# A change to a kernel

A Trainium2 kernel in raw Bass. Each change is traced through the code before it is run; then its result is given, and at the end why.

## The kernel

This version passes the check below. Parts that the changes do not touch are left out, as marked.

~~~python
import concourse.bass as bass
from concourse import mybir
from contextlib import ExitStack
def vit_tower(nc, x0, x1, x2, w0t, w1t, w2t, b012, wft, bf, idx0, idx1, idx2, w_qkv, w_out, b_out, ln_g, ln_b,
              wrt, ew1, eb1, ew2, eb2, c_ident, c_tri, c_interp1, c_interp2, c_iota, out):
    fp32, bf16, i32, u32 = mybir.dt.float32, mybir.dt.bfloat16, mybir.dt.int32, mybir.dt.uint32
    ALU, ACT, AX = mybir.AluOpType, mybir.ActivationFunctionType, mybir.AxisListType
    ds = bass.ds
    P = 128
    B, T, E = out.shape
    TT = T // P
    NT = B * TT
    GP = 16
    C0, C1, C2 = (a.shape[1] // B for a in (x0, x1, x2))
    T1, T2 = idx1.shape[0] // GP, idx2.shape[0] // GP
    EM = w0t.shape[1]
    KH = E // 2
    HD, HEADS = 16, E // 16
    U, HU = 4, HEADS // 4
    HH = HEADS // 2
    G, GU = HEADS // 4, 4
    TURN, READY = (1, 0, 3, 2), (2, 4, 4)
    NPART = 3
    QPART, KPART = (0, 1, 2, 0, 1, 0), (0, 0, 0, 1, 1, 2)
    KS = len(QPART) * HD
    KM = KS + NPART
    X0, X1, X2 = GP * C0, GP * C1, GP * C2
# ... lines 28 to 35 stand in the diff
    TOPK = 2
    PAIRS = TOPK * NT
    NTILE = PAIRS + NE - 1
    SEEN = 11
    NEARLY = 15
    assert TOPK * TT * SEEN - (NE - 1) >= NEARLY and NEARLY % 3 == 0
    NREST = NTILE - NEARLY
    LATE = NTILE - 3 * NE // 8
    AHEAD = 2
    NLANE, BY3, SHIFT = NREST // 4, 171, 9
    assert all(n * BY3 >> SHIFT == n // 3 for n in range(P))
    SEG = P + NT * P
    RW, PR = E + 16, 16
    OFF = 2 * NT * P + P + 2 * P * PR
# ... lines 50 to 57 stand in the diff
    assert NK * RT == E and NK == 3
    NW = 3
    NTOK, FIRST = NT * P, NT * P + P
    bias_d = nc.dram_tensor("expert_biases", (NE, P, FC + E), fp32).ap()
    pair_d = nc.dram_tensor("pair_rows", (2 * OFF, E), fp32).ap()
    ctx = ExitStack()
    with ctx:
        def sb(name, shape, dt=fp32):
            return ctx.enter_context(nc.sbuf_tensor(name, shape, dt))
        def ps(name, shape):
            return ctx.enter_context(nc.psum_tensor(name, shape, fp32))
        def sem(name):
            return ctx.enter_context(nc.semaphore(name))
        ident = sb("ident", [P, P])
        ident16 = sb("ident16", [P, P], bf16)
        tri = sb("tri", [P, P])
        tri16 = sb("tri16", [P, P], bf16)
        ones16 = sb("ones16", [P, P], bf16)
        ones = sb("ones", [P, P])
        mhalf = sb("mhalf", [P, TT])
        epsc = sb("epsc", [P, TT])
# ... lines 79 to 85 stand in the diff
        bf_b = sb("bf_b", [P, E])
        wT = sb("wT", [EM, X2 + X1 + X0])
        w1f = sb("w1f", [KH, NX1, E])
        w0f = sb("w0f", [P, E])
        hbias = sb("hbias", [P, E])
        HF = P // 2
        hl = [sb(f"hl{p}", [P, T]) for p in range(2)]
        LV1 = [slice(p * HF, p * HF + T1) for p in range(2)]
        LV0 = [slice((1 - p) * HF, (1 - p) * HF + X0) for p in range(2)]
        LV2 = [slice((1 - p) * HF + X0, (1 - p) * HF + X0 + T2) for p in range(2)]
        wqkv = sb("wqkv", [KH, 2, 3 * E])
        wo = sb("wo", [KH + 1, 2, E])
        wr = sb("wr", [KH, 2, NE])
        lng_b = sb("lng_b", [P, E])
        lnb_b = sb("lnb_b", [P, E])
        i0 = sb("i0", [P, TT, GP], i32)
        i1 = sb("i1", [P, T1 * GP // P], i32)
        i2 = sb("i2", [P, T2 * GP // P], i32)
        n_shared, n_pixels = 17800, 5840
        shared = sb("shared", [P, n_shared])
        pixels = sb("pixels", [P, n_pixels])
        def carve(memory, size):
            at = [0]
            def part(shape, dt=fp32):
                n = 1
                for d in shape[1:]:
                    n *= d
                if dt == bf16:
                    n //= 2
                a = memory[0:shape[0], at[0]:at[0] + n]
                at[0] += n
                assert at[0] <= size
                if dt != fp32:
                    a = a.bitcast(dt)
                names = "abcd"[:len(shape) - 1]
                if len(shape) == 2:
                    return a
                return a.rearrange(f"p ({' '.join(names)}) -> p {' '.join(names)}",
                                   **dict(zip(names[1:], shape[2:])))
            return part
        early_pixels = carve(pixels, n_pixels)
# ... lines 127 to 133 stand in the diff
        st1 = sb("st1", [P, TT, 6])
        mv1 = sb("mv1", [P, TT, 2])
        rs1 = sb("rs1", [P, TT])
        var1 = sb("var1", [P, TT])
        xn1 = sb("xn1", [P, TT, E])
        early = carve(shared, n_shared)
# ... lines 140 to 147 stand in the diff
        qs.append(early([KM, HEADS, T], bf16))
        ks.append(early([KM, HEADS, T], bf16))
        pT = early([P, HEADS, 2 * T])
        N_QK1 = NPART * QC * T // 2 + QC * T + HEADS * T
        N_X2 = B // B2 * (2 * X2 + E) + 2 * TOPK * TT + 2 * PR
        v = [sb(f"v{p}", [P, TT, HEADS, 2 * HD]) for p in range(2)]
        negmax = sb("negmax", [P, TT, HEADS])
        nmr = sb("nmr", [P, 2, TT, HH])
        nm = sb("nm", [P, 2, TT, NPART, HH], bf16)
        nmT = sb("nmT", [NPART * HH, 2, T], bf16)
        x1T_ = [sb("x1T", [KH, 2, T])]
        LIVE = 2 * T + TT * (2 * NE + 16 + TOPK) + TT * NE // 2 + TOPK * TT * (2 * NE + 1)
        over_x2 = carve(shared, N_QK1 + N_X2)
        over_x2([P, N_QK1 + N_X2 - LIVE])
        x1T_.append(over_x2([KH, 2, T]))
        lm = over_x2([P, TT, NE + 8])
        ls = over_x2([P, TT, NE + TOPK])
        ix = over_x2([P, TT, 8], u32)
        hot = over_x2([P, TOPK, TT, NE])
        cnt = over_x2([P, TT, NE], bf16)
        prod = over_x2([P, TOPK, TT, NE])
# ... lines 169 to 179 stand in the diff
        onT = sb("onT", [KH + 1, 2 * T])
        yb = sb("yb", [P, TT, E])
        st2 = sb("st2", [P, TT, 6])
        mv2 = sb("mv2", [P, TT, 2])
        rs2 = sb("rs2", [P, TT])
        var2 = sb("var2", [P, TT])
        yn = sb("yn", [P, TT, E])
        yg = sb("yg", [P, TT, E])
        yl = sb("yl", [P, TT, E])
        st3 = sb("st3", [P, TT, 6])
        mv3 = sb("mv3", [P, TT, 2])
        rs3 = sb("rs3", [P, TT])
        var3 = sb("var3", [P, TT])
        xr = [sb(f"xr{p}", [P, TT, TOPK, RW]) for p in range(2)]
        padt = sb("padt", [P, PR, RW])
        x2T = sb("x2T", [KH, 2 * T])
# ... lines 196 to 207 left out
        b1r = sb("b1r", [NE, FF])
        b1T = sb("b1T", [P, NE, FC])
# ... lines 210 to 220 left out
        late = carve(pixels, n_pixels)
# ... lines 222 to 250 left out
        under_q0 = carve(shared, N_QK1 + N_X2 - LIVE)
        w1h = [under_q0([P, NK, FF // 2]) for w in range(NW)]
        w2b = [under_q0([P, FC, E]) for w in range(NW)]
        bias = [under_q0([P, FC + E]) for w in range(NW)]
        CT, NC = 4, NT // 4
        over_q1 = carve(shared, n_shared)
# ... lines 257 to 261 left out
        pair = [part[0:NC], part[NC:2 * NC]]
        BK = ps("BK", [P, 8, 512])
        S, ST, M0, M1 = BK[:, 0:HU, :], BK[:, HU:2 * HU, :], BK[:, 6, :], BK[:, 7, :]
        def own_bank(n, which):
            return which == 1 and isinstance(n, int) and n == 0
        H = [[BK[:, b + c // HC, c % HC * P:(c % HC + 1) * P] for c in range(FC)] for b in (0, 6, 4)]
        LO, HI = slice(0, RT), slice(RT, P)
        XT = BK[:, 2:4, 0:P].rearrange("p h (s t) -> p h s t", s=2)
        Y = [BK[:, 4 + h, 0:E] for h in range(2)]
        def hidden(t):
            if t < NEARLY:
                return H[2 if t == 1 else 0]
            return H[(t - NEARLY + 1) % 2]
        names = ("ld_const ld_fold ld_idx0 ld_idx1 ld_idx2 ga0 ga1 ga2 dve_init pool_init act_xs "
                 "pe_xT pe_h pe_x1T pe_q pe_k pe_v pe_s pe_nmT pe_st pe_pv "
# ... lines 277 to 283 stand in the diff
                 "out_done dve_lane st_bias m_b0 m_b1 m_b2 r_hot").split()
        s = {n: sem(n) for n in names}
        N_QK = 16 * (NPART + len(KPART))
        n_fold, n_const = 16 * 9, 16 * 13
        block = ctx.enter_context(nc.Block())
        LAST, DEFER = B - 1, 3
        def over_images(eng, step, low, high, first, drain=None):
            def present(i):
                return lambda d: 0 <= i + d < B
            def everywhere(d):
                return True
            for i in range(-high, first):
                step(i, i % 2, present(i))
            with eng.Fori(1, B // 2 - 2) as k:
                step(2 * k + first - 2, first % 2, everywhere)
# ... lines 299 to 310 left out
        def moe_loads(sp):
# ... lines 312 to 314 left out
            def rows(t):
# ... lines 316 to 346 left out
            rows(0)
            rows(1)
# ... lines 349 to 351 left out
            rows(2)
# ... lines 353 to 356 left out
            rows(3)
# ... lines 358 to 379 left out
            for c in range(NC):
                for k, row in ((0, 0), (1, FIRST)):
                    sp.dma_start(pair[k][c], pair_d[row:row + NTOK, :].rearrange("(p t) e -> p t e", t=NT)
# ... lines 383 to 412 left out
        def t_up(pe, t):
# ... lines 414 to 419 left out
            for c in range(HC):
                for k in range(NK):
                    for h, rows in enumerate((LO, HI)):
                        last = nc.tensor.matmul(hidden(t)[h * HC + c], w1h[w][rows, (k + h) % NK, c * P:(c + 1) * P],
                                                xtT[p][rows, k, :], start=(c == 0 and k == 0), stop=(k == NK - 1),
                                                skip_group_check=True)
            last.then_inc(s["m_s1"], 1)
        def t_down(pe, t):
# ... lines 428 to 431 left out
            if t >= LATE:
                nc.tensor.matmul(Y[0], ident[:, :], bias[w][:, FC:FC + E], start=True, stop=False)
                for c in range(FC):
                    last = nc.tensor.matmul(Y[0], hT[p][:, c * P:(c + 1) * P], w2b[w][:, c, :],
                                            start=False, stop=(c == FC - 1))
                last.then_inc(s["m_s2"], 1)
                return
            for c in range(FC):
                for h, rows in enumerate((LO, HI)):
                    last = nc.tensor.matmul(Y[h], hT[p][rows, c * P:(c + 1) * P], w2b[w][rows, c, :],
                                            start=(c == 0), stop=(c == FC - 1))
# ... lines 443 to 454 left out
        def t_gelu(act, t):
# ... lines 456 to 460 left out
            for c in range(FC):
                last = nc.scalar.activation(hT[p][:, c * P:(c + 1) * P], hidden(t)[c], ACT.Gelu, bias=bias[w][:, c:c + 1])
            last.then_inc(s["m_gelu"], 1)
        def late_across(act, t):
# ... lines 465 to 468 left out
            nc.scalar.activation(xtT[p][:, 0:2, :].rearrange("p s (h t) -> p s h t", h=2),
                                 XT[:, :, :, :].rearrange("p h s t -> p s h t"), ACT.Copy)
            nc.scalar.activation(xtT[p][LO, 2, :].rearrange("p (h t) -> p h t", h=2), XT[HI, :, 1, :], ACT.Copy)
            nc.scalar.activation(xtT[p][HI, 2, :].rearrange("p (h t) -> p h t", h=2), XT[LO, :, 0, :], ACT.Copy) \
                .then_inc(s["m_xT"], 1)
        def late_copied(act, t):
# ... lines 475 to 477 left out
            nc.scalar.activation(ysum[r][:, :], Y[0], ACT.Copy).then_inc(s["m_y"], 1)
# ... lines 479 to 515 left out
        def running(dve, first, a, b):
# ... lines 517 to 521 left out
            assert sh == NE == 2 * PAD
# ... lines 523 to 604 left out
        def t_biased(dve, t):
# ... lines 606 to 609 left out
            then(dve, V.tensor_tensor(ysum[r][:, :], Y[0], bias[w][:, FC:FC + E], ALU.add))
            V.tensor_tensor(ysum[r][:, :], Y[1], ysum[r][:, :], ALU.add).then_inc(s["m_y"], 1)
        def moe_vector(dve):
# ... lines 613 to 628 left out
            dve.wait_ge(s["pool_r"], B)
            dve.wait_ge(s["r_hot"], 2)
            for c in range(NC):
                dve.wait_ge(s[f"ld_p{c}"], 32)
                at = range(c * CT, (c + 1) * CT)
                for t in at:
                    last = V.scalar_tensor_tensor(hr[:, t, :], pair[0][c][:, t - c * CT, :], r_gate[0][:, t:t + 1],
# ... lines 636 to 638 left out
                for t in at:
                    last = V.scalar_tensor_tensor(hr[:, t, :], pair[1][c][:, t - c * CT, :], r_gate[1][:, t:t + 1],
# ... lines 641 to 644 left out
            nc.gpsimd.indirect_dma_start(pair_d, bass.IndirectOffsetOnAxis(t_dst[:, t:t + 1], 0),
                                         ysum[t % NB][:, :], None).then_inc(s[f"m_sc{t % NB}"], 16)
        def t_fetch(pool, t):
            if t == NEARLY:
                pool.wait_ge(s["r_tab"], 1)
                for p in range(2):
                    pool.wait_ge(s[f"st_id{p}"], 16 * TOPK * TT * B // 2 + 16)
            pool.wait_ge(s["m_xT"], t - NB + 1)
            at = pool.value_load(rowi[0:1, t:t + 1], min_val=0, max_val=NE * SEG + P * PR - P)
            nc.gpsimd.dma_start(xt[t % NB][:, :], slot_d[ds(at, P), :]).then_inc(s[f"m_f{t % NB}"], 16)
        def moe_gpsimd(pool):
            for t in range(NEARLY - 5, NTILE):
                if t + 5 < NTILE:
                    t_fetch(pool, t + 5)
                t_place(pool, t)
# ... lines 660 to 666 stand in the diff
                (w2s[:, :, :], w2t.rearrange("(c p) e -> p c e", p=P)),
                (w1s[:, :, :], w1t.rearrange("(c p) e -> p c e", p=KH)),
                (w0s[:, :], w0t),
                (wf[:, :, :], wft.rearrange("(l e) n -> e l n", l=3)),
                *((bcol[:, l:l + 1], b012[l * EM:(l + 1) * EM, :]) for l in range(3)),
                (b1r[:, :], eb1),
            ]
            for dst, src in fold_inputs:
                sp.dma_start(dst, src).then_inc(s["ld_fold"], 16)
            before_rows = [
                (bf_b[:, :], bf.rearrange("a n -> (a n)").partition_broadcast(P)),
                *((hl[p][LV2[p], :], c_interp2) for p in range(2)), *((hl[p][LV1[p], :], c_interp1) for p in range(2)),
            ]
            behind_rows = [
                (wqkv[:, :, :], w_qkv.rearrange("(c p) n -> p c n", p=KH)),
                (tri[:, :], c_tri), (iota[:, :], c_iota),
                (wo[0:KH, :, :], w_out.rearrange("(c p) n -> p c n", p=KH)),
                (wo[KH:KH + 1, 1, :], b_out.rearrange("(a n) -> a n", a=1)),
                (wr[:, :, :], wrt.rearrange("(c p) n -> p c n", p=KH)),
# ... lines 686 to 711 left out
                    return
                at = 0
                for nq in range(NPART, 0, -1):
                    sp.dma_start(qs[p][at * HD:(at + nq) * HD, :, :],
                                 src[0:nq].rearrange("b (d h) t -> b d h t", d=HD)).then_inc(s[f"ld_qk{p}"], 16)
                    at += nq
            def step(i, p, on):
                q = 1 - p
                if on(1):
                    st_qk(i + 1, q, 0)
                    st_qk(i + 1, q, 1)
                    ld_qk(i + 1, q, 0)
                if on(0):
                    a_mx(i, p, 0)
                if on(1):
# ... lines 727 to 750 stand in the diff
            over_images(sp, step, 0, 1, 3)
            moe_loads(sp)
        @block.tensor
        def _(pe):
            pe.wait_ge(s["ld_fold"], n_fold)
            def transpose(dst, src, n):
# ... lines 757 to 810 stand in the diff
                pe.wait_ge(s["act_o1"], B // 4)
                pe.wait_ge(s["dve_wf"], 2)
                pe.wait_ge(s["ld_o2"], 32)
            def keep(n):
                for _ in range(n):
                    nc.tensor.matmul(ST[:, 0, 0:E], ident[:, :], lng_b[:, :], start=True, stop=True)
            def f_xT(n):
                for c in range(TT):
                    last = transpose(M0[0:X0, c * P:(c + 1) * P], xs0[:, c, :, :].rearrange("p g c -> p (g c)"), P)
                last.then_inc(s["pe_xT"], 1)
            def f_h(n, p):
                pe.wait_ge(s["act_xT"], n + 1)
                for c in range(TT):
                    last = nc.tensor.matmul(M0[:, c * E:(c + 1) * E], hl[p][:, c * P:(c + 1) * P],
                                            hrow[:, ds(n, 1), :].rearrange("p a e -> p (a e)"), start=True, stop=True)
                last.then_inc(s["pe_h"], 1)
            def f_x1T(n):
                pe.wait_ge(s["dve_x1"], n + 1)
                for c in range(2):
                    for t in range(TT):
                        last = transpose(M0[0:KH, (c * TT + t) * P:(c * TT + t + 1) * P],
                                         xn1[:, t, c * KH:(c + 1) * KH], P)
# ... lines 833 to 893 left out
            def b_onT(j, dst=M1):
                pe.wait_ge(s["dve_on"], TT * j + TT)
                for c in range(2):
                    for t in range(TT):
                        f = on[:, t, :, :].rearrange("p h d -> p (h d)")
                        last = transpose(dst[0:KH, (c * TT + t) * P:(c * TT + t + 1) * P],
                                         f[:, c * KH:(c + 1) * KH], P)
                last.then_inc(s["pe_onT"], 1)
            def b_y(j):
                pe.wait_ge(s["act_onT"], j + 1)
                for t in range(TT):
                    for c in range(2):
                        last = nc.tensor.matmul(M1[:, t * E:(t + 1) * E],
                                                onT[0:KH + c, (c * TT + t) * P:(c * TT + t + 1) * P], wo[0:KH + c, c, :],
                                                start=(c == 0), stop=(c == 1))
                last.then_inc(s["pe_yat"], 1)
            def b_x2T(j, dst=M1):
                pe.wait_ge(s["dve_x2"], j + 1)
                for c in range(2):
                    for t in range(TT):
                        last = transpose(dst[0:KH, (c * TT + t) * P:(c * TT + t + 1) * P],
                                         x2c[:, t, c * KH:(c + 1) * KH], P)
# ... lines 916 to 1039 left out
            def drain():
# ... lines 1041 to 1061 left out
                a_pv(j, p, 1, BK[:, HU + 1, :])
                a_pv(j, p, 2, BK[:, HU + 2, :])
# ... lines 1064 to 1112 left out
                t_down(pe, 9)
                t_up(pe, 11)
                t_rows(pe, 12)
                t_down(pe, 10)
                for t in range(12, NEARLY):
                    t_up(pe, t)
                    t_rows(pe, t + 1)
                    t_down(pe, t - 1)
            fold()
            level2()
            level1()
            pe.wait_ge(s["ld_const"], n_const)
            pe.wait_ge(s["dve_init"], 4)
            over_images(pe, step, -3, 3, 3, drain)
            moe_tensor(pe)
# ... lines 1128 to 1158 stand in the diff
                wait_prev(act, s["pe_h"], n - 1)
                nc.scalar.activation(hl[p][LV0[p], :], M0[0:X0, 0:T], ACT.Copy).then_inc(s["act_xT"], 1)
            def f_x1T(n, p):
                act.wait_ge(s["pe_x1T"], n + 1)
                wait_prev(act, s["pe_v"], n - 1)
                nc.scalar.activation(x1T_[p][:, :, :].rearrange("p c t -> p (c t)"), M0[0:KH, :], ACT.Copy) \
                    .then_inc(s["act_x1T"], 1)
            def f_qk(n, p, which, ready, done):
                act.wait_ge(ready, n + 1)
                wait_prev(act, s[f"st_q{'B' if which else 'A'}{1 - p}"], (16 if which else 48) * half(n + 1, 1 - p))
                part = qk[:, 0, STAGE[which], :]
                src = M1 if own_bank(n, which) else M0
                nc.scalar.activation(part, src[:, 0:part.shape[1] * T].rearrange("p (c t) -> p c t", t=T), ACT.Copy) \
                    .then_inc(done, 1)
            def f_qk2(n, which, ready, done):
                act.wait_ge(ready, n + 1)
                c = STAGE[which]
                nc.scalar.activation(qk[:, 1, c, :], qkr[:, c, :], ACT.Copy).then_inc(done, 1)
            def f_v(n, p):
                act.wait_ge(s["pe_v"], n + 1)
                wait_prev(act, s["pe_pv"], G * (n - 1))
                nc.scalar.activation(v[p][:, :, :, 0:HD],
                                     M0[:, 0:TT * E].rearrange("p (t h d) -> p t h d", t=TT, d=HD), ACT.Copy) \
                    .then_inc(s["act_v"], 1)
            def a_nmT(i, v):
                act.wait_ge(s["pe_nmT"], 2 * i + v + 1)
                wait_prev(act, s[f"ld_mx{v}"], 16 * i)
                nc.scalar.activation(nmT[:, v, :], M1[0:NPART * HH, 0:T], ACT.Copy).then_inc(s["act_nmT"], 1)
# ... lines 1187 to 1192 left out
            def a_oT(i, u, src=M1):
# ... lines 1194 to 1196 left out
                nc.scalar.activation(oT[:, u, :], src[:, 0:T], ACT.Copy).then_inc(s["act_oT"], 1)
            def b_onT(j, src=M1):
                act.wait_ge(s["pe_onT"], j + 1)
                wait_prev(act, s["pe_yat"], j)
                nc.scalar.activation(onT[0:KH, :], src[0:KH, :], ACT.Copy).then_inc(s["act_onT"], 1)
            def b_x2T(j, src=M1):
                act.wait_ge(s["pe_x2T"], j + 1)
                wait_prev(act, s["pe_lg"], j)
                nc.scalar.activation(x2T[:, :], src[0:KH, :], ACT.Copy).then_inc(s["act_x2T"], 1)
            def f_xs(n):
                wait_prev(act, s["pe_xT"], n)
                nc.scalar.activation(xs0[:, :, :, :].rearrange("p t g c -> p (t g) c"),
                                     g0[:, :, :, ds(n * C0, C0)].rearrange("p t g c -> p (t g) c"), ACT.Copy) \
                    .then_inc(s["act_xs"], 1)
            def f_h(n):
                act.wait_ge(s["pe_h"], n + 1)
                nc.scalar.activation(hr[:, ds(TT * n, TT), :], M0[:, 0:TT * E].rearrange("p (t e) -> p t e", e=E), ACT.Copy) \
                    .then_inc(s["act_h"], 1)
            def b_yb(j):
                act.wait_ge(s["pe_yat"], j + 1)
                wait_prev(act, s["dve_yn"], j)
                nc.scalar.activation(yb[:, :, :], M1[:, 0:TT * E].rearrange("p (t e) -> p t e", e=E), ACT.Copy) \
# ... lines 1219 to 1222 left out
            def b_xc(j, p):
                act.wait_ge(s[f"st_id{p}"], 16 * TOPK * TT * half(j, p) + 16)
                act.wait_ge(s["dve_x2"], j + 1)
                nc.scalar.activation(xr[p][:, :, :, 0:E], x2c[:, :, :].unsqueeze(2).to_broadcast([P, TT, TOPK, E]), ACT.Copy) \
# ... lines 1227 to 1271 left out
            def drain():
# ... lines 1273 to 1285 left out
                a_oT(j, 1, BK[:, HU + 1, :])
                a_oT(j, 2, BK[:, HU + 2, :])
# ... lines 1288 to 1311 left out
            act.wait_ge(s["ga0"], 16 * TT * GP)
# ... lines 1313 to 1315 left out
        def _(dve):
# ... lines 1317 to 1320 left out
            nc.vector.memset(onT[KH:KH + 1, :], 1.0)
# ... lines 1322 to 1325 left out
            for l in range(3):
                last = nc.vector.tensor_scalar(brep[:, l, :], ones[0:EM, :], bcol[:, l:l + 1], None, ALU.mult)
            last.then_inc(s["dve_b"], 1)
# ... lines 1329 to 1351 left out
            def lanes():
                made = [0]
                def then(ins):
                    made[0] += 1
                    ins.then_inc(s["dve_lane"], 1)
                    dve.wait_ge(s["dve_lane"], made[0])
                third, rest, at, tail, off = lane
                V = nc.vector
                dve.wait_ge(s["dve_init"], 5)
                then(V.tensor_scalar(lane_i[0][:, :], pid[:, :], float(BY3), None, ALU.mult))
                then(V.tensor_scalar(lane_i[1][:, :], lane_i[0][:, :], SHIFT, None, ALU.arith_shift_right))
                then(V.tensor_copy(third[:, :], lane_i[1][:, :]))
                then(V.scalar_tensor_tensor(rest[:, :], third[:, :], -3.0, pid[:, :], ALU.mult, ALU.add))
                then(V.scalar_tensor_tensor(at[:, :], rest[:, :], float(NLANE), third[:, :], ALU.mult, ALU.add))
# ... lines 1366 to 1389 stand in the diff
                for t in range(TT):
                    last = nc.vector.bn_stats(st[:, t, :], src(t))
                last.then_inc(done_st, 1)
                apart(dve)
                dve.wait_ge(done_st, n + 1)
                for t in range(TT):
                    last = nc.vector.bn_aggr(mv[:, t, :], st[:, t, :])
                last.then_inc(done_mv, 1)
            def normalize(dst, src, mv, rs):
                for t in range(TT):
                    last = nc.vector.tensor_scalar(dst(t), src(t), mv[:, t, 0:1], rs[:, t:t + 1],
                                                   ALU.subtract, ALU.mult)
                return last
            def f_hst(n):
# ... lines 1404 to 1413 left out
            def f_qk(n, which, ready, done):
# ... lines 1415 to 1418 left out
                nc.vector.scalar_tensor_tensor(qkr[:, c, :], src[:, 0:part.shape[1] * T].rearrange("p (c t) -> p c t", t=T),
# ... lines 1420 to 1441 left out
            def b_yn(j):
                dve.wait_ge(s["pool_rs2"], j + 1)
                wait_prev(dve, s["pool_h2"], j)
                normalize(lambda t: yn[:, t, :], lambda t: yb[:, t, :], mv2, rs2).then_inc(s["dve_yn"], 1)
            def b_stats(j):
                apart(dve)
                dve.wait_ge(s["pool_h2"], j + 1)
# ... lines 1449 to 1451 left out
            def b_x2(j):
                dve.wait_ge(s["pool_rs3"], j + 1)
                wait_prev(dve, s["pool_r"], j)
# ... lines 1455 to 1552 left out
            def ln_own(j):
                hj = hr[:, TT * j:TT * j + TT, :]
                dve.wait_ge(s["dve_yn"], j + 1)
                dve.wait_ge(s["pool_h2"], j)
# ... lines 1557 to 1640 left out
        def _(pool):
            nc.gpsimd.memset(mhalf[:, :], -0.5)
            nc.gpsimd.memset(epsc[:, :], EPS).then_inc(s["pool_init"], 1)
            nc.gpsimd.iota(pid_i[:, :], [[1, 1]], base=0, channel_multiplier=1).then_inc(s["pool_init"], 1)
            for p in range(2):
                for k in range(TOPK):
                    last = nc.gpsimd.iota(vid_i[:, p, k, :], [[1, TT]], base=k * FIRST + TT * (p - 2),
                                          channel_multiplier=NT)
            last.then_inc(s["pool_init"], 1)
            for p in range(2):
                last = nc.gpsimd.iota(pad_i[:, p, :], [[1, PR]], base=FIRST + NTOK + p * P * PR, channel_multiplier=PR)
            last.then_inc(s["pool_init"], 1)
            nc.gpsimd.iota(place_i[:, :], [[1, NEARLY // 3], [NEARLY // 3, 3]], base=0, channel_multiplier=0) \
                .then_inc(s["pool_init"], 1)
            nc.gpsimd.memset(cum[:, :, :, :], 1.0).then_inc(s["pool_init"], 1)
            pool.wait_ge(s["ld_idx2"], 16)
# ... lines 1657 to 1663 stand in the diff
            pool.wait_ge(s["ld_idx0"], 16)
# ... lines 1665 to 1683 stand in the diff
            pool.wait_ge(s["dve_init"], 5)
            nc.gpsimd.dma_start(slot_d[0:NE * SEG, :].rearrange("(e s) c -> e s c", e=NE)[:, 0:P, :]
                                .rearrange("e (b r) c -> e b (r c)", r=PR),
                                padt[:, :, :].rearrange("p r c -> p (r c)")).then_inc(s["st_id0"], 16)
            nc.gpsimd.dma_start(slot_d[NE * SEG:NE * SEG + P * PR, :].rearrange("(p r) c -> p (r c)", r=PR),
                                padt2[:, :, :].rearrange("p r c -> p (r c)")).then_inc(s["st_id1"], 16)
            def rsqrt(rs, mv, var, ready, free, added, done, n):
                pool.wait_ge(ready, n + 1)
                wait_prev(pool, free, n)
                nc.gpsimd.tensor_tensor(var[:, :], mv[:, :, 1], epsc[:, :], ALU.add).then_inc(added, 1)
                pool.wait_ge(added, n + 1)
                nc.gpsimd.tensor_tensor(rs[:, :], var[:, :], mhalf[:, :], ALU.pow).then_inc(done, 1)
            def f_qk3(n, which, ready, done):
                pool.wait_ge(ready, n + 1)
# ... lines 1698 to 1712 left out
            def ln(j):
                hj = hr[:, ds(TT * j, TT), :]
                pool.wait_ge(s["dve_yn"], j + 1)
                nc.gpsimd.tensor_tensor(yg[:, :, :], yn[:, :, :], lng_b[:, :].unsqueeze(1).to_broadcast([P, TT, E]),
                                        ALU.mult).then_inc(s["pool_ln"], 1)
                pool.wait_ge(s["pool_ln"], 2 * j + 1)
                nc.gpsimd.tensor_tensor(yl[:, :, :], yg[:, :, :], lnb_b[:, :].unsqueeze(1).to_broadcast([P, TT, E]),
                                        ALU.add).then_inc(s["pool_ln"], 1)
                pool.wait_ge(s["pool_ln"], 2 * j + 2)
                nc.gpsimd.tensor_tensor(hj, hj, yl[:, :, :], ALU.add).then_inc(s["pool_h2"], 1)
                apart(pool)
                pool.wait_ge(s["pool_h2"], j + 1)
            def res(j):
# ... lines 1726 to 1728 left out
                nc.gpsimd.tensor_tensor(hj, hj, x2c[:, :, :], ALU.add).then_inc(s["pool_r"], 1)
# ... lines 1730 to 1739 left out
            def step(i, p, on):
                if on(1):
                    f_qk3(i + 1, 0, s["act_q2"], s["pool_q3"])
                if on(-3):
                    rsqrt(rs3, mv3, var3, s["dve_mv3"], s["dve_x2"], s["pool_var3"], s["pool_rs3"], i - 3)
# ... lines 1745 to 1755 left out
                if on(-2):
                    rsqrt(rs2, mv2, var2, s["dve_mv2"], s["dve_yn"], s["pool_var2"], s["pool_rs2"], i - 2)
                if on(2):
                    rsqrt(rs1, mv1, var1, s["dve_mv1"], s["dve_x1"], s["pool_var1"], s["pool_rs1"], i + 2)
# ... lines 1760 to 1767 left out
            def rs2_(j):
                rsqrt(rs2, mv2, var2, s["dve_mv2"], s["dve_yn"], s["pool_var2"], s["pool_rs2"], j)
            def rs3_(j):
                rsqrt(rs3, mv3, var3, s["dve_mv3"], s["dve_x2"], s["pool_var3"], s["pool_rs3"], j)
# ... lines 1772 to 1834 left out
def kernel(**inputs):
# ... lines 1836 to 1841 left out
    B, C, H, _ = x.shape
    T, P = 256, 128
# ... lines 1844 to 1850 left out
    arrays = {
        "x0": patches(1), "x1": patches(2), "x2": patches(4),
# ... lines 1853 to 1855 left out
        "idx0": a[k + "idx0"], "idx1": a[k + "idx1"], "idx2": a[k + "idx2"],
# ... lines 1857 to 1860 left out
        "c_interp1": _interpolation(a[k + "idx1"].size // 16, T),
        "c_interp2": _interpolation(a[k + "idx2"].size // 16, T),
# ... lines 1863 to 1866 left out
    args = [nc.dram_tensor(n, v.shape, mybir.dt.from_np(v.dtype), kind="ExternalInput").ap()
            for n, v in arrays.items()]
    args.append(nc.dram_tensor("out", (B, T, 192), mybir.dt.float32, kind="ExternalOutput").ap())
# ... lines 1870 to 1872 left out
~~~

## The check

Each version is built for the chip and then run in the instruction-level simulator with its race detector on. The run must end, and the outputs must be finite and agree with the reference within bounds. A version can fail by a data race, a semaphore race, a deadlock, NaN or inf, wrong values, a read of memory that it has not written, or a refusal by the build. The simulator fills memory that was never written with NaN and refuses most reads of bytes that still belong to an earlier tile. The race detector takes semaphore waits and drains, with what follows from them, as order. Queue order serves between TensorE's matmuls and transposes, except in the row-tile case below; on another engine it does not order a compute instruction's write after an earlier compute instruction's read, whatever the distance. It also counts as data races, when nothing orders them, two engines on one PSUM bank and 32-partition quadrant, reads included; two matmuls from different row tiles of one tiling mode into one bank and quadrant; and two Pool instructions in which different Q7 cores both read or both write the same 16 partitions, the cores being counted from each operand's start partition. A wait on an engine's compute instruction covers its earlier compute instructions. Most reads of SBUF or PSUM bytes last written under another tensor's name are refused, padding included.

## Change 1, to the kernel above

~~~diff
--- before.py
+++ after.py
@@ -28,8 +28,9 @@
     QC = 2 * E // P
     STAGE = (slice(0, 2), slice(2, QC))
     RUNS = {0: ((0, 0, P), (1, 0, E - P), (1, E - P, P)), 1: ((2, 0, P),)}
-    NX1, NX2 = X1 // KH, X2 // P
+    NX1, NX2 = X1 // KH, X2 // KH
     G1, B2 = GP // NX1, P // T2
+    assert T2 * NX2 == P and T1 * NX1 == P and NX2 * (T2 * GP // P) == GP and G1 == T1 * GP // P
     assert X0 + T2 + T1 == P
     NE, _, FF = ew1.shape
     FC = FF // P
@@ -50,8 +51,6 @@
     EPS = 1e-5
     SCALE = 1.0 / HD ** 0.5
     slot_d = nc.dram_tensor("slot_rows", (NE * SEG + P * PR, RW), fp32).ap()
-    g1_d = nc.dram_tensor("level1_patches", (idx1.shape[0], x1.shape[1]), fp32).ap()
-    g2_d = nc.dram_tensor("level2_patches", (B, idx2.shape[0], C2), fp32).ap()
     o2_d = nc.dram_tensor("level2_rows", (B * T2, E), fp32).ap()
     qk_d = nc.dram_tensor("qk_parts", (2, 2, NPART, E, T), bf16).ap()
     RT, HC, NK = P // 2, FC // 2, 2 * E // P
@@ -79,7 +78,7 @@
         warm = sb("warm", [P, 1])
         w0s = sb("w0s", [X0, EM])
         w1s = sb("w1s", [KH, NX1, EM])
-        w2s = sb("w2s", [P, NX2, EM])
+        w2s = sb("w2s", [P, X2 // P, EM])
         wf = sb("wf", [EM, 3, E])
         bcol = sb("bcol", [EM, 3])
         brep = sb("brep", [EM, 3, P])
@@ -127,7 +126,6 @@
         g2 = early_pixels([P, T2 * GP // P, B * C2])
         g1r = early_pixels([P, T1 * GP // P, B * C1])
         g0 = early_pixels([P, TT, GP, B * C0])
-        g1 = carve(pixels, n_pixels)([T1, GP, B * C1])
         hrow = carve(pixels, n_pixels)([P, B, E])
         xs0 = sb("xs0", [P, TT, GP, C0])
         hr = sb("hr", [P, NT, E])
@@ -140,8 +138,8 @@
         qk = early([P, NPART, QC, T], bf16)
         qkr = early([P, QC, T])
         qs, ks = [early([KM, HEADS, T], bf16)], [early([KM, HEADS, T], bf16)]
-        x2r = early([P, B // B2, X2])
-        x2Ts = early([P, B // B2, NX2, P])
+        x2Ts = early([KH, B * T2, NX2])
+        early([P, 2 * B // B2 * X2 - B * T2 * NX2])
         o2s = early([P, B // B2, E])
         vid_i = early([P, 2, TOPK, TT], i32)
         pad_i = early([P, 2, PR], i32)
@@ -169,11 +167,11 @@
         rks = over_x2([P, TOPK, TT])
         under_qs = carve(shared, n_shared)
         under_qs([P, N_QK1 + N_X2])
-        g1t = under_qs([P, B // 2, X1])
-        under_qs([P, B // 2, X1])
+        g2t = under_qs([P, B, KH])
+        x1Ts = under_qs([KH, B // 2, NX1, P])
+        g1t = under_qs([P, B, KH])
         padt2 = under_qs([P, PR, RW])
-        x1Ts = under_qs([KH, B // 2, NX1, P])
-        w2f = sb("w2f", [P, NX2, E])
+        w2f = sb("w2f", [KH, NX2, E])
         oT = sb("oT", [P, G, T])
         rden = sb("rden", [P, TT, HEADS])
         on = sb("on", [P, TT, HEADS, HD])
@@ -277,7 +275,7 @@
                  "pe_oT pe_onT pe_yat pe_x2T pe_lg act_xT act_x1T act_q act_k act_nmT act_exp "
                  "act_oT act_onT act_x2T dve_max pool_nmp pool_nm dve_on dve_rden act_h dve_st1 dve_mv1 dve_x1 dve_q dve_k pool_q3 pool_k3 act_q2 act_k2 act_v "
                  "act_yb dve_st2 dve_mv2 dve_yn dve_st3 dve_mv3 dve_x2 dve_lg dve_pick dve_ls dve_cnt dve_pr dve_adr act_ex pe_rk act_xc dve_ln pool_vid st_id0 st_id1 pool_rs1 pool_rs2 pool_rs3 "
-                 "pe_wT act_wT pe_wf act_wf dve_wf dve_g1 dve_b pe_x2T_ act_x2T_ pe_o2 dve_o2 st_o2 ld_x2 ld_o2 pe_x1T_ act_x1T_ pe_o1 act_o1 st_g2 st_g1 ld_g1 st_qA0 st_qA1 st_qB0 st_qB1 ld_qk0 ld_qk1 ld_mx0 ld_mx1 pool_var1 pool_var2 pool_var3 pool_ln pool_h2 pool_r "
+                 "pe_wT act_wT pe_wf act_wf dve_wf act_g2 dve_g1 dve_b pe_x2T_ act_x2T_ pe_o2 dve_o2 st_o2 ld_o2 pe_x1T_ act_x1T_ pe_o1 act_o1 st_qA0 st_qA1 st_qB0 st_qB1 ld_qk0 ld_qk1 ld_mx0 ld_mx1 pool_var1 pool_var2 pool_var3 pool_ln pool_h2 pool_r "
                  "r_dve r_diagd pe_row pe_tot r_tab r_early "
                  "m_x0 m_x1 m_x2 m_x3 m_wa0 m_wa1 m_wa2 m_wb0 m_wb1 m_wb2 m_f0 m_f1 m_f2 m_f3 m_tr m_xT m_s1 m_gelu m_s2 m_y "
                  "m_sc0 m_sc1 m_sc2 m_sc3 ld_p0 ld_p1 ld_p2 ld_p3 ld_p4 ld_p5 ld_p6 ld_p7 c_first c_out "
@@ -660,7 +658,9 @@
         @block.sync
         def _(sp):
             sp.dma_start(i2[:, :], idx2.rearrange("(p c) -> p c", p=P)).then_inc(s["ld_idx2"], 16)
-            sp.dma_start(i1[:, :], idx1.rearrange("(p c) -> p c", p=P)).then_inc(s["ld_idx1"], 16)
+            for c in range(NX1):
+                sp.dma_start(i1[c * T1:(c + 1) * T1, :], idx1.rearrange("(t h g) -> h t g", h=NX1, g=G1)[c]) \
+                    .then_inc(s["ld_idx1"], 16)
             sp.dma_start(i0[:, :, :], idx0.rearrange("(c p g) -> p c g", c=TT, g=GP)).then_inc(s["ld_idx0"], 16)
             fold_inputs = [
                 (ident[:, :], c_ident),
@@ -727,24 +727,11 @@
                     ld_qk(i + 1, q, 1)
                 if on(0):
                     a_mx(i, p, 1)
-            by_image = g2_d.rearrange("b (p c) n -> c p b n", p=P)
-            rows = g2_d.rearrange("(k b) (t g) n -> k (b t) (g n)", b=B2, g=GP)
-            sp.wait_ge(s["ga2"], 16 * (T2 * GP // P))
-            for c in range(T2 * GP // P):
-                sp.dma_start(by_image[c], g2[:, c, :].rearrange("p (b n) -> p b n", n=C2)).then_inc(s["st_g2"], 16)
             for dst, src in behind_rows:
                 sp.dma_start(dst, src).then_inc(s["ld_const"], 16)
-            sp.wait_ge(s["st_g2"], 16 * (T2 * GP // P))
-            for k in range(B // B2):
-                sp.dma_start(x2r[:, k, :], rows[k]).then_inc(s["ld_x2"], 16)
-            sp.wait_ge(s["ga1"], 16 * (T1 * GP // P))
-            sp.dma_start(g1_d.rearrange("(p c) n -> p c n", p=P), g1r[:, :, :]).then_inc(s["st_g1"], 16)
-            sp.wait_ge(s["st_g1"], 16)
-            sp.dma_start(g1[:, :, :], g1_d.rearrange("(t g) n -> t g n", g=GP)).then_inc(s["ld_g1"], 16)
             sp.wait_ge(s["dve_o2"], 1)
             sp.dma_start(o2_d.rearrange("(k q) e -> q k e", q=P), o2s[:, :, :]).then_inc(s["st_o2"], 16)
             sp.wait_ge(s["st_o2"], 16)
-            sp.wait_ge(s["dve_g1"], 1)
             for p in range(2):
                 sp.dma_start(hrow[LV2[p], p::2, :], o2_d.rearrange("(k a t) e -> a t k e", a=2, t=T2)[p]) \
                     .then_inc(s["ld_o2"], 16)
@@ -757,54 +744,54 @@
                 return nc.tensor.matmul(dst, src, ident[0:n, 0:n], start=True, stop=True, is_transpose=True)
             def fold():
                 flat = BK[:, 0:2, :].rearrange("p b n -> p (b n)")
-                for c in range(NX2):
+                for c in range(X2 // P):
                     transpose(flat[0:EM, c * P:(c + 1) * P], w2s[:, c, :], P)
                 for c in range(NX1):
                     transpose(flat[0:EM, X2 + c * KH:X2 + (c + 1) * KH], w1s[:, c, :], KH)
                 transpose(flat[0:EM, X2 + X1:X2 + X1 + X0], w0s[:, :], X0).then_inc(s["pe_wT"], 1)
                 pe.wait_ge(s["act_wT"], 1)
                 for c in range(NX2):
-                    nc.tensor.matmul(BK[:, 2 + c // 2, c % 2 * E:(c % 2 + 1) * E], wT[:, c * P:(c + 1) * P], wf[:, 2, :],
+                    nc.tensor.matmul(BK[0:KH, 2 + c // 2, c % 2 * E:(c % 2 + 1) * E], wT[:, c * KH:(c + 1) * KH], wf[:, 2, :],
                                      start=True, stop=True)
                 for c in range(NX1):
                     at = X2 + c * KH
-                    nc.tensor.matmul(BK[0:KH, 5, c * E:(c + 1) * E], wT[:, at:at + KH], wf[:, 1, :], start=True, stop=True)
+                    nc.tensor.matmul(BK[0:KH, 6, c * E:(c + 1) * E], wT[:, at:at + KH], wf[:, 1, :], start=True, stop=True)
                 for p in range(2):
-                    nc.tensor.matmul(BK[LV0[p], 6, 0:E], wT[:, X2 + X1:X2 + X1 + X0], wf[:, 0, :], start=True, stop=True)
+                    nc.tensor.matmul(BK[LV0[p], 7, 0:E], wT[:, X2 + X1:X2 + X1 + X0], wf[:, 0, :], start=True, stop=True)
                 pe.wait_ge(s["dve_b"], 1)
                 for l in range(3):
-                    last = nc.tensor.matmul(BK[:, 6, E:2 * E], brep[:, l, :], wf[:, l, :], start=(l == 0), stop=(l == 2))
+                    last = nc.tensor.matmul(BK[:, 7, E:2 * E], brep[:, l, :], wf[:, l, :], start=(l == 0), stop=(l == 2))
                 for c in range(FC):
-                    last = transpose(BK[:, 7, c * NE:(c + 1) * NE], b1r[:, c * P:(c + 1) * P], NE)
+                    last = transpose(BK[:, 7, 2 * E + c * NE:2 * E + (c + 1) * NE], b1r[:, c * P:(c + 1) * P], NE)
                 last.then_inc(s["pe_wf"], 1)
             def level2():
-                pe.wait_ge(s["ld_x2"], 16 * (B // B2))
-                pe.wait_ge(s["act_wf"], 1)
+                pe.wait_ge(s["act_g2"], 1)
+                for h in range(2):
+                    if h:
+                        pe.wait_ge(s["act_wf"], 1)
+                    for b in range(h * B2, (h + 1) * B2):
+                        last = transpose(BK[0:KH, b // 4, b % 4 * P:(b % 4 + 1) * P], g2t[:, b, :], P)
+                    last.then_inc(s["pe_x2T_"], 1)
+                pe.wait_ge(s["dve_g1"], 1)
+                for h in range(2):
+                    if h:
+                        pe.wait_ge(s["act_wf"], 2)
+                        pe.wait_ge(s["dve_wf"], 1)
+                    for b in range(h * B2, (h + 1) * B2):
+                        pair = BK[0:KH, 4 + b // 4, :].rearrange("p (k c a t) -> p k c a t", k=2, c=NX1, a=2)
+                        last = transpose(pair[:, b % 4 // 2, :, b % 2, :], g1t[:, b, :], P)
+                    last.then_inc(s["pe_x1T_"], 1)
                 for k in range(B // B2):
+                    pe.wait_ge(s["act_x2T_"], k + 1)
                     for c in range(NX2):
-                        at = k * NX2 + c
-                        last = transpose(BK[:, at // 4, at % 4 * P:(at % 4 + 1) * P], x2r[:, k, c * P:(c + 1) * P], P)
-                last.then_inc(s["pe_x2T_"], 1)
-                pe.wait_ge(s["dve_wf"], 1)
-                pe.wait_ge(s["dve_g1"], 1)
-                for b in range(B // 2):
-                    for c in range(NX1):
-                        at = b * NX1 + c
-                        last = transpose(BK[0:KH, 3 + at // 4, at % 4 * P:(at % 4 + 1) * P],
-                                         g1t[:, b, c * KH:(c + 1) * KH], P)
-                last.then_inc(s["pe_x1T_"], 1)
-                pe.wait_ge(s["act_x2T_"], 1)
-                for k in range(B // B2):
-                    for c in range(NX2):
-                        last = nc.tensor.matmul(BK[:, 7, k * E:(k + 1) * E], x2Ts[:, k, c, :], w2f[:, c, :],
+                        last = nc.tensor.matmul(BK[:, 0, k * E:(k + 1) * E], x2Ts[:, k * P:(k + 1) * P, c], w2f[:, c, :],
                                                 start=(c == 0), stop=(c == NX2 - 1))
                 last.then_inc(s["pe_o2"], 1)
             def level1():
-                pe.wait_ge(s["act_x1T_"], 1)
-                pe.wait_ge(s["dve_o2"], 1)
                 for b in range(B // 2):
+                    pe.wait_ge(s["act_x1T_"], b // 4 + 1)
                     for c in range(NX1):
-                        last = nc.tensor.matmul(BK[:, b // 2, b % 2 * E:(b % 2 + 1) * E], x1Ts[:, b, c, :],
+                        last = nc.tensor.matmul(BK[:, 2 + b // 2, b % 2 * E:(b % 2 + 1) * E], x1Ts[:, b, c, :],
                                                 w1f[:, c, :], start=(c == 0), stop=(c == NX1 - 1))
                     if b % 2:
                         last.then_inc(s["pe_o1"], 1)
@@ -1128,31 +1115,37 @@
         @block.scalar
         def _(act):
             def copies():
+                act.wait_ge(s["ga2"], 16 * (T2 * GP // P))
+                nc.scalar.activation(g2t[:, :, :].rearrange("p b (c n) -> p c b n", n=C2),
+                                     g2[:, :, :].rearrange("p c (b n) -> p c b n", n=C2), ACT.Copy).then_inc(s["act_g2"], 1)
                 act.wait_ge(s["pe_wT"], 1)
                 nc.scalar.activation(wT[:, :], BK[0:EM, 0:2, :].rearrange("p b n -> p (b n)")[:, 0:X2 + X1 + X0],
                                      ACT.Copy).then_inc(s["act_wT"], 1)
                 act.wait_ge(s["pe_wf"], 1)
                 nc.scalar.activation(w2f[:, :, :].rearrange("p (b c) e -> p b c e", c=2),
-                                     BK[:, 2:5, 0:2 * E].rearrange("p b (c e) -> p b c e", e=E), ACT.Copy)
-                nc.scalar.activation(w1f[:, :, :], BK[0:KH, 5, 0:2 * E].rearrange("p (c e) -> p c e", e=E), ACT.Copy) \
+                                     BK[0:KH, 2:6, 0:2 * E].rearrange("p b (c e) -> p b c e", e=E), ACT.Copy) \
                     .then_inc(s["act_wf"], 1)
-                nc.scalar.activation(b1T[:, :, :], BK[:, 7, 0:FC * NE].rearrange("p (c e) -> p e c", e=NE), ACT.Copy) \
+                nc.scalar.activation(w1f[:, :, :], BK[0:KH, 6, 0:2 * E].rearrange("p (c e) -> p c e", e=E), ACT.Copy) \
                     .then_inc(s["act_wf"], 1)
-                act.wait_ge(s["pe_x2T_"], 1)
-                nc.scalar.activation(x2Ts[:, :, :, :].rearrange("p k c t -> p (k c t)"),
-                                     BK[:, 0:3, :].rearrange("p b n -> p (b n)"), ACT.Copy).then_inc(s["act_x2T_"], 1)
-                act.wait_ge(s["act_wf"], 2)
+                for h in range(2):
+                    act.wait_ge(s["pe_x2T_"], h + 1)
+                    nc.scalar.activation(x2Ts[:, h * P:(h + 1) * P, :].rearrange("p m g -> p (m g)"),
+                                         BK[0:KH, 2 * h:2 * h + 2, :].rearrange("p b n -> p (b n)"), ACT.Copy) \
+                        .then_inc(s["act_x2T_"], 1)
+                for h in range(2):
+                    act.wait_ge(s["pe_x1T_"], h + 1)
+                    nc.scalar.activation(x1Ts[:, h * 4:(h + 1) * 4, :, :].rearrange("p k c t -> p (k c t)"),
+                                         BK[0:KH, 4 + 2 * h:6 + 2 * h, :].rearrange("p b n -> p (b n)"), ACT.Copy) \
+                        .then_inc(s["act_x1T_"], 1)
+                act.wait_ge(s["dve_wf"], 1)
                 nc.scalar.dma_start(bias_d[:, :, 0:FC].rearrange("e p c -> p e c"), b1T[:, :, :]).then_inc(s["st_bias"], 16)
                 nc.scalar.dma_start(bias_d[:, :, FC:FC + E], eb2.unsqueeze(1).to_broadcast([NE, P, E])) \
                     .then_inc(s["st_bias"], 16)
-                act.wait_ge(s["pe_x1T_"], 1)
-                nc.scalar.activation(x1Ts[:, :, :, :].rearrange("p b c t -> p (b c t)"),
-                                     BK[0:KH, 3:7, :].rearrange("p b n -> p (b n)"), ACT.Copy).then_inc(s["act_x1T_"], 1)
                 for b in range(B // 4):
                     act.wait_ge(s["pe_o1"], b + 1)
                     for p in range(2):
                         last = nc.scalar.activation(hrow[LV1[p], 4 * b + p:4 * b + p + 3:2, :],
-                                                    BK[LV1[p], b, 0:2 * E].rearrange("p (k e) -> p k e", e=E), ACT.Copy)
+                                                    BK[LV1[p], 2 + b, 0:2 * E].rearrange("p (k e) -> p k e", e=E), ACT.Copy)
                     last.then_inc(s["act_o1"], 1)
             def f_xT(n, p):
                 act.wait_ge(s["pe_xT"], n + 1)
@@ -1366,24 +1359,23 @@
                 V.tensor_scalar(tail[:, :], pid[:, :], float(3 * NLANE), None, ALU.is_ge)
                 then(V.tensor_tensor(off[:, :], pid[:, :], at[:, :], ALU.subtract))
                 then(V.scalar_tensor_tensor(place_of[:, :], off[:, :], tail[:, 0:1], at[:, :], ALU.mult, ALU.add))
+            dve.wait_ge(s["ga1"], 16 * G1)
+            nc.vector.tensor_copy(g1t[:, :, :].rearrange("p b (g c) -> p g b c", c=C1),
+                                  g1r[:, :, :].rearrange("p g (b c) -> p g b c", c=C1)).then_inc(s["dve_g1"], 1)
             lanes()
             dve.wait_ge(s["pe_wf"], 1)
-            nc.vector.tensor_tensor(hbias[:, :], BK[:, 6, E:2 * E], bf_b[:, :], ALU.add)
+            nc.vector.tensor_tensor(hbias[:, :], BK[:, 7, E:2 * E], bf_b[:, :], ALU.add)
             for p in range(2):
-                last = nc.vector.tensor_copy(w0f[LV0[p], :], BK[LV0[p], 6, 0:E])
+                nc.vector.tensor_copy(w0f[LV0[p], :], BK[LV0[p], 7, 0:E])
+            last = nc.vector.tensor_copy(b1T[:, :, :], BK[:, 7, 2 * E:2 * E + FC * NE].rearrange("p (c e) -> p e c", e=NE))
             last.then_inc(s["dve_wf"], 1)
-            dve.wait_ge(s["ld_g1"], 16)
-            for p in range(2):
-                last = nc.vector.tensor_copy(g1t[p * HF:p * HF + T1, :, :].rearrange("t k (g c) -> t k g c", c=C1),
-                                             g1[:, :, :].rearrange("t g (k a c) -> t k g a c", a=2, c=C1)[:, :, :, p, :])
-            last.then_inc(s["dve_g1"], 1)
             dve.wait_ge(s["dve_wf"], 1)
-            dve.wait_ge(s["dve_g1"], 1)
+            dve.wait_ge(s["pe_x1T_"], 2)
             for p in range(2):
                 last = nc.vector.tensor_copy(hrow[LV0[p], p::2, :], w0f[LV0[p], :].unsqueeze(1).to_broadcast([X0, B // 2, E]))
             last.then_inc(s["dve_wf"], 1)
             dve.wait_ge(s["pe_o2"], 1)
-            nc.vector.tensor_tensor(o2s[:, :, :], BK[:, 7, 0:2 * E].rearrange("p (k e) -> p k e", e=E),
+            nc.vector.tensor_tensor(o2s[:, :, :], BK[:, 0, 0:2 * E].rearrange("p (k e) -> p k e", e=E),
                                     hbias[:, :].unsqueeze(1).to_broadcast([P, B // B2, E]), ALU.add) \
                 .then_inc(s["dve_o2"], 1)
             def norm_stats(src, st, mv, done_st, done_mv, n):
@@ -1657,7 +1649,7 @@
             for c in range(T2 * GP // P):
                 nc.gpsimd.indirect_dma_start(g2[:, c, :], None, x2,
                                              bass.IndirectOffsetOnAxis(i2[:, c:c + 1], 0)).then_inc(s["ga2"], 16)
-            pool.wait_ge(s["ld_idx1"], 16)
+            pool.wait_ge(s["ld_idx1"], 32)
             for c in range(T1 * GP // P):
                 nc.gpsimd.indirect_dma_start(g1r[:, c, :], None, x1,
                                              bass.IndirectOffsetOnAxis(i1[:, c:c + 1], 0)).then_inc(s["ga1"], 16)
@@ -1665,19 +1657,6 @@
             for c in range(TT):
                 for g in range(GP):
                     at = c * GP + g
-                    if at == 9:
-                        pool.wait_ge(s["act_wf"], 2)
-                        pool.wait_ge(s["dve_wf"], 1)
-                    if at == 12:
-                        pool.wait_ge(s["act_x2T_"], 1)
-                    if at == 17:
-                        pool.wait_ge(s["dve_g1"], 1)
-                    if at == 20:
-                        pool.wait_ge(s["act_x1T_"], 1)
-                    if at == 24:
-                        pool.wait_ge(s["dve_o2"], 1)
-                    if at == 29:
-                        pool.wait_ge(s["ld_o2"], 32)
                     nc.gpsimd.indirect_dma_start(g0[:, c, g, :], None, x0,
                                                  bass.IndirectOffsetOnAxis(i0[:, c, g:g + 1], 0)) \
                         .then_inc(s["ga0"], 16)
~~~

### Trace

Step 1. Hunks in order.
- Constants: NX2 becomes X2 // KH; a new assert.
- `g1_d`, `g2_d`, `g1`, `x2r` go. `w2s` keeps its size as `X2 // P`.
- `x2Ts` becomes [KH, B*T2, NX2] plus filler. `under_qs` holds `g2t`, `x1Ts`, `g1t`, `padt2`. `w2f` becomes [KH, NX2, E].
- Semaphores: `act_g2` added; `ld_x2`, `st_g2`, `st_g1`, `ld_g1` removed.
- SP: `i1` is loaded in NX1 pieces; the DRAM bounces and a `dve_g1` wait go.
- PE: fold, level2 and level1 use new banks and waits.
- ACT: `g2t` copy first, split copies, bias DMA behind `dve_wf`.
- DVE: `g1t` copy before `lanes()`, bank 7, b1T, o2 from bank 0.
- Pool: `ld_idx1` 32; six pacing waits removed.

Step 2. Numbers. T=256, E=192, KH=96. The bank indices give B=16, B2=8, T2=16, T1=64, X0=48, and C0, C1, C2 = 3, 12, 48. So X2=768, NX2=8, X1=192, NX1=2, G1=8. Asserts: 16*8=128, 64*2=128, 8*2=16, 8=8; all hold.

Step 3. Carves, in fp32 words. N_QK1 = 1152+768+3072 = 4992. `x2Ts` takes 256*8 = 2048 and the filler 3072-2048 = 1024, equal to the old 1536+1536, so `o2s`, `vid_i` and `pad_i` keep their places. N_X2 = 3496, so `under_qs` starts at 8488: `g2t` 8488-10024 (qs[1]), `x1Ts` 10024-12072 (ks[1] and the start of pT), `g1t` 12072-13608, `padt2` 13608-16936 (under pT, which is 11560-17704). The end is below 17800. The parts are disjoint.

Step 4. Can ks[1] hold static rows that `x1Ts` would destroy? `ld_qk` fills data rows and KM = 99, so rows 96-98 may be set once; the setting line is left out. `x1Ts` covers partitions 0-95 only and leaves those rows alone. Later writers of qs[1], ks[1] and pT depend on PE work behind level1, by which time PE has read `g2t`, `g1t` and `x1Ts`. `padt2` was already wholly under pT, including its first heads; the wait guarding the first pT write is not printed.

Step 5. Level 2 values. i2 partition p, column c is idx2 entry 2p+c = 16t+g, so p = 8t + g//2 and c = g%2. `g2t[p, b, c*48+n]` transposed puts feature c*48+n on the row and 8t+g' on the column at flat b*128. `x2Ts` flat m*8+g' with m = 16b+t is the same number. The half h copies 128*8 = 1024 words from two banks. The matmul on `x2Ts[:, k*P:(k+1)*P, c]` meets `w2f[:, c, :]`, features 96c..96c+95, matching g = 2g'+c. Row k*128+q of o2 is image*16+t, what the `(k a t)` view expects.

Step 6. Level 1 values. `i1[h*64+t, g']` = idx1[16t+8h+g']; the two loads reach 32, which Pool awaits in full. `g1t[p, b, g'*12+c]` transposed gives columns h*64+t, written to `pair[:, b%4//2, :, b%2, :]`. For b=0 this is bank 4, words 0-63 and 128-191; b=1 fills 64-127 and 192-255; b=15 goes to bank 7, k=1, a=1. The copy into `x1Ts` [pair, c, a*64+t] is flat. Is a stepped transpose output harmful? The Trainium skill's PSUM page limits the two-slot trouble to 1- and 2-byte elements; these are fp32. The output has 128 elements per partition in one bank.

Step 7. Fold. w2f products, c=0..7, fill banks 2-5 on partitions 0-95; w1f in bank 6; w0 and the bias sum in bank 7 words 0-383, b1 from 384. The w2b carve under the 7832-word cap fits FC=6; with NE=8 it ends at 432. NE's own line is left out. The bias group's first flag clears bank bits only after the w0 matmuls, and the later transposes come after the group's stop (l == 2) and overwrite other columns, so no open sum is lost.

Step 8. Bank reuse.
- Banks 0,1: `wait_ge(s["act_wT"], 1)` in fold precedes the g2t transposes.
- Banks 2,3: `act_wf` 1, after the w2f copy; banks 4,5 are covered too.
- Banks 6,7: `act_wf` 2 and `dve_wf` 1; the latter is on the last of DVE's bank-7 reads.
- o2 in bank 0: k=0 waits `act_x2T_` 1, whose copy read banks 0,1.
- level1 banks 2,3: `act_x2T_` 2 was passed in level2; banks 4,5 need `act_x1T_` 1, held from b=0. While b=0..3 runs, ACT may read 6,7, which differ.

Does dropping `dve_o2` let PE rewrite bank 0 under DVE? Level1 ends with `act_o1`, `dve_wf` 2 and `ld_o2` 32; ld_o2 follows st_o2, which follows `dve_o2`. That closes bank 0 and banks 2-5 as well.

Step 9. `hrow` covers pixels words 0-3071, over `g2` and `g1r`; `g0` is 3072-4607. DVE's write follows `pe_x1T_` 2, which PE reaches after `act_g2` and `dve_g1`, so both readers are done, DVE's own read included. ACT's write follows `pe_o1`; SP's follows `dve_o2`, itself behind that chain.

Step 10. Cycle hunt. ACT waits ga2 (Pool, i2 only), then pe_wT. PE needs `dve_b`, which DVE gives before waiting ga1 = 8*16 = 128. pe_wf feeds ACT and DVE; PE's h=1 waits need only those. act_x2T_ 2 precedes ACT's x1 copies, and PE issues both x1 halves before waiting on it. act_o1 reaches 4. No loop appears. Pool's dropped waits guarded nothing in `g0`, which is disjoint from `g2`, `g1r` and `hrow`.

Step 11. Remaining hazards. b1T is now DVE's, and the ACT DMA waits `dve_wf` 1. SP's constants are issued without the ga2 wait, into tensors of their own among those printed. bf_b's wait for hbias is not printed, and hbias is still read after pe_wf. The local `pair` in level2 does not replace the outer list. All three-dimensional copies stay at three free dims.

Step 12. Space. `w2f` grows from 6*192 to 8*192 words, 1536 bytes per partition, with no other named tensor growing. The full sum cannot be formed, because several allocations are left out.

Step 13. No fault is met on the printed lines. The riskiest access is DVE's bank-0 read of o2 against later PE writes, closed by `pe.wait_ge(s["ld_o2"], 32)` at the end of level1. The residual doubts are the 1536 bytes and the builder's view of the split transpose output. The forecast is a pass.

Verdict before the run: it passes the check (chance of passing: 80 in 100).

### Result

The version passed the check.

## Why change 1 passed

A near version failed with a data race:

~~~text
PsumBankConflict: PSUM bank conflict (core 0): DVE READ(BK) and the earlier Activation READ(BK) both use PSUM bank 7, partitions 0-31, and nothing orders them: the earlier instruction is Activation instruction #5 and engine DVE is only synchronized with Activation instructions through #2.
Prior Instruction I-9359 : ACT Activation out=[dt.float32@b1T_set:[[96, 128], [1, 96]]] in=[dt.float32@BK_set+3968:[[4096, 128], [1, 16], [16, 6]], 0, 1, 0] func=ActivationFunctionType.Copy  update:S[act_wf]++1
[cut]
~~~

From that version to this one:

~~~diff
--- before.py
+++ after.py
@@ -169,7 +169,7 @@
         under_qs([P, N_QK1 + N_X2])
         g2t = under_qs([P, B, KH])
+        x1Ts = under_qs([KH, B // 2, NX1, P])
         g1t = under_qs([P, B, KH])
         padt2 = under_qs([P, PR, RW])
-        x1Ts = under_qs([KH, B // 2, NX1, P])
         w2f = sb("w2f", [KH, NX2, E])
         oT = sb("oT", [P, G, T])
@@ -1126,6 +1126,5 @@
                                      BK[0:KH, 2:6, 0:2 * E].rearrange("p b (c e) -> p b c e", e=E), ACT.Copy) \
                     .then_inc(s["act_wf"], 1)
-                nc.scalar.activation(w1f[:, :, :], BK[0:KH, 6, 0:2 * E].rearrange("p (c e) -> p c e", e=E), ACT.Copy)
-                nc.scalar.activation(b1T[:, :, :], BK[:, 7, 2 * E:2 * E + FC * NE].rearrange("p (c e) -> p e c", e=NE), ACT.Copy) \
+                nc.scalar.activation(w1f[:, :, :], BK[0:KH, 6, 0:2 * E].rearrange("p (c e) -> p c e", e=E), ACT.Copy) \
                     .then_inc(s["act_wf"], 1)
                 for h in range(2):
@@ -1139,5 +1138,5 @@
                                          BK[0:KH, 4 + 2 * h:6 + 2 * h, :].rearrange("p b n -> p (b n)"), ACT.Copy) \
                         .then_inc(s["act_x1T_"], 1)
-                act.wait_ge(s["act_wf"], 2)
+                act.wait_ge(s["dve_wf"], 1)
                 nc.scalar.dma_start(bias_d[:, :, 0:FC].rearrange("e p c -> p e c"), b1T[:, :, :]).then_inc(s["st_bias"], 16)
                 nc.scalar.dma_start(bias_d[:, :, FC:FC + E], eb2.unsqueeze(1).to_broadcast([NE, P, E])) \
@@ -1368,5 +1367,6 @@
             nc.vector.tensor_tensor(hbias[:, :], BK[:, 7, E:2 * E], bf_b[:, :], ALU.add)
             for p in range(2):
-                last = nc.vector.tensor_copy(w0f[LV0[p], :], BK[LV0[p], 7, 0:E])
+                nc.vector.tensor_copy(w0f[LV0[p], :], BK[LV0[p], 7, 0:E])
+            last = nc.vector.tensor_copy(b1T[:, :, :], BK[:, 7, 2 * E:2 * E + FC * NE].rearrange("p (c e) -> p e c", e=NE))
             last.then_inc(s["dve_wf"], 1)
             dve.wait_ge(s["dve_wf"], 1)
~~~

The place most easily broken is PSUM bank 7. The fold now puts three results there: w0, the bias sum (`BK[:, 7, E:2 * E]`) and the expert biases from word 2 * E. ACT and DVE both wake on `pe_wf` 1. In the kernel before the change, the fold put only the b1 columns in bank 7, and DVE's reads of fold results were of bank 6.

The near version let ACT copy b1T from bank 7 while DVE read the same bank. Its message names ACT reading `BK_set+3968`, which is 7 * 512 + 384, and a DVE read of bank 7, partitions 0-31. DVE was synchronized with ACT only through #2, and the ACT copy is #5. The DVE instruction is not printed; likely it is the hbias add. The Trainium skill's PSUM page counts ScalarE and VectorE reads of one bank and quadrant as a collision, and the message applies the same rule.

Here b1T is filled by `nc.vector.tensor_copy(b1T[:, :, :], BK[:, 7, ...])`, so every bank-7 fold read is on DVE. That copy raises `dve_wf`. `act.wait_ge(s["dve_wf"], 1)` orders the bias DMA after it, and PE's `pe.wait_ge(s["dve_wf"], 1)` holds the second x1 transposes. ACT's later bank-7 read waits `pe_x1T_` 2, so it follows too.

On a chip. No chip run of this version is shown, and a pass in the simulator leaves that open.

The trace in hindsight. The forecast was right. Steps 8 and 11 decided it: `dve_wf` sits on DVE's last bank-7 read, and the DMA waits for it. No step tested an ACT read against a DVE read of bank 7; step 13 put the risk in bank 0 instead.

Step 7 is false: "with NE=8 it ends at 432". The near message shows 16 by 6, so NE is 16 and the columns end at 384 + 96 = 480, still inside the bank. Its "7832-word cap" is also false: with NE 16, LIVE is 760, and 8488 - 760 = 7728. FC=6 holds, since the three carves need 7506.

Step 7 is also wrong that NE's own line is left out: `NE, _, FF = ew1.shape` stands in the first hunk, and only the shape of `ew1` is not printed, so 8 was a guess. Step 1 is false where it counts six pacing waits removed from Pool: the diff removes seven waits, at six values of `at`. Step 4 left the pT guard open. The pass settles, for the simulator, the extra 1536 bytes and the split transpose output.

To carry over. When fold results are repacked into fewer PSUM banks, list every engine that reads each bank after the shared wait. Two engines reading one bank and quadrant, even at disjoint columns, need an order or a single reader.
